# A change to a kernel

A Trainium2 kernel in raw Bass. Each change is traced through the code before it is run; then its result is given, and at the end why.

## The inputs

From the reference program:

~~~python
kernel_name = 'mk_early_fusion_d1_tok_img768_r4_5f6175'
~~~

The reference program's inputs, by name, type and shape:

~~~text
x: float32 [16, 224, 224, 3]
txt: float32 [16, 128, 192]
L0_tok_W: float32 [3840, 192]
L0_tok_b: float32 [192]
L0_attn_in_proj_w: float32 [16, 768, 192]
L0_attn_conv_w: float32 [16, 384, 1, 4]
L0_attn_conv_b: float32 [16, 384]
L0_attn_x_proj_w: float32 [16, 80, 384]
L0_attn_dt_proj_w: float32 [16, 384, 48]
L0_attn_dt_proj_b: float32 [16, 384]
L0_attn_A_log: float32 [16, 384, 16]
L0_attn_D: float32 [16, 384]
L0_attn_out_proj_w: float32 [16, 192, 384]
L0_attn_norm_w: float32 [16, 192]
L0_attn_final_norm_w: float32 [192]
L0_ffn_gate_weight: float32 [16, 192]
L0_ffn_Wg: float32 [16, 768, 192]
L0_ffn_Wu: float32 [16, 768, 192]
L0_ffn_Wd: float32 [16, 192, 768]
L0_ffn_Ws_g: float32 [384, 192]
L0_ffn_Ws_u: float32 [384, 192]
L0_ffn_Ws_d: float32 [192, 384]
~~~

## The kernel

This version passes the check below. Parts that the changes do not touch are left out, as marked.

~~~python
from contextlib import ExitStack
import numpy as np
import concourse.bass as bass
from concourse import mybir
ALU = mybir.AluOpType
ACT = mybir.ActivationFunctionType
F32 = mybir.dt.float32
BF16 = mybir.dt.bfloat16
F16 = mybir.dt.float16
I32 = mybir.dt.int32
U32 = mybir.dt.uint32
B = 16
# ... lines 13 to 17 left out
L = PATCHES + TXT
T = B * L
H = 192
HC = H // 2
I, N, R, KC, NL = 384, 16, 48, 4, 16
IT = I // 128
XROWS = 112
RB = R + 1
NQ = 4
# ... lines 27 to 33 stand in the diff
CAP = -(-T // E_N * 2)
FE, FS = 768, 384
EF, SF = FE // 128, FS // 128
CH = 8
CW = T // CH
TS = 108
TPL = L // TS
TPC = CW // TS
SL = CAP // TS
assert CAP == CW == TPC * TS and L == TPL * TS and CAP == SL * TS and CAP == 2 * L
BIAS = 32
def wait(eng, s, value):
    if not isinstance(value, int) or value > 0:
        eng.wait_ge(s, value)
# ... lines 48 to 53 left out
def reached(eng, s, count):
    if not isinstance(count, int) or count > 0:
        eng.wait_ge(s, count + BIAS)
def raise_counts(eng, *sems):
    for s in sems:
        eng.sem_inc(s, BIAS)
def embed(nc, cst, x_T, ins, raw_tables):
    patches, tok_w, tok_b, text, sel_raw, A_all = (
# ... lines 62 to 87 left out
    with ExitStack() as ctx:
        def sb(name, shape, dt=F32):
            return ctx.enter_context(nc.sbuf_tensor(name, shape, dt))
        def sem(name):
            return ctx.enter_context(nc.semaphore(name))
        w = sb("tok_w5", [HC, 5, 8, H])
# ... lines 94 to 100 stand in the diff
        s_x = [sem("s_x0"), sem("s_x1")]
        s_v = sem("s_v")
        s_mm = sem("s_mm")
        s_ev = sem("s_ev")
        s_cst = sem("s_cst")
        s_tab = sem("s_tab")
        with nc.Block() as block:
            @block.sync
            def _(sp):
                sp.dma_start(w[:, :, :, :].rearrange("p k c d -> p (k c d)"), tok_w).then_inc(s_w, 16)
                sp.dma_start(bias[:, :], tok_b).then_inc(s_w, 16)
                for i, (r, c, at, n, image) in enumerate(chunks):
                    wait(sp, s_mm, 2 * (i - 1))
# ... lines 114 to 140 left out
            def _(pe):
                pe.wait_ge(s_v, 20)
                for i, (r, c, at, n, image) in enumerate(chunks):
                    pe.wait_ge(s_x[i % 2], 16 * (i // 2 + 1))
                    for half in range(2):
                        wait(pe, s_ev, 2 * i + half - 3)
                        for kc in range(8):
# ... lines 148 to 150 left out
                            mm = pe.matmul(acc[:, 2 * (i % 2) + half, 0:n],
                                           wv[:, kc, edge_h + 2 * edge_w, half * HC:(half + 1) * HC],
                                           x_in[i % 2][:, kc, 0:n], start=(kc == 0), stop=(kc == 7))
                        mm.then_inc(s_mm, 1)
# ... lines 155 to 165 stand in the diff
                act.wait_ge(s_w, 32)
                for i, (r, c, at, n, image) in enumerate(chunks):
                    for half in range(2):
                        act.wait_ge(s_mm, 2 * i + half + 1)
                        out, shape = place(half, r, c, image)
                        src = acc[:, 2 * (i % 2) + half, 0:n]
                        if "r" in shape:
                            src = src.rearrange("p (b r c) -> p b r c", **shape)
                        elif "b" in shape:
                            src = src.rearrange("p (b c) -> p b c", **shape)
                        act.activation(out, src, ACT.Identity, bias=bias[:, half:half + 1]).then_inc(s_ev, 1)
def first_norm(nc, cst, x_T, h_rows):
    with ExitStack() as ctx:
        sq = ctx.enter_context(nc.sbuf_tensor("ln_sq", [HC, 2, L], F32))
        rs = ctx.enter_context(nc.sbuf_tensor("ln_rs", [HC, L], F32))
        ps = ctx.enter_context(nc.psum_tensor("ln_ps", [HC, 2, BANK], F32))
# ... lines 182 to 184 left out
        s_sq = ctx.enter_context(nc.semaphore("s_ln_squares"))
# ... lines 186 to 188 left out
        ones96 = cst["ones96"]
        with nc.Block() as block:
# ... lines 191 to 202 left out
            def _(pe):
                def step(b, centre=True, scale=True):
                    if centre:
                        after(pe, s_cen, 2 * b + 2)
                        for half in range(2):
                            mm = pe.matmul(ps[:, 0, 0:L], ones96[:, :], x_T[:, half, tokens(b + 1)],
                                           start=(half == 0), stop=(half == 1))
                        mm.then_inc(s_mean, 1)
                    if scale:
                        pe.wait_ge(s_sq, b + 1)
                        after(pe, s_rs, 2 * b)
                        for half in range(2):
                            mm = pe.matmul(ps[:, 1, 0:L], ones96[:, :], sq[:, half, :], start=(half == 0), stop=(half == 1))
# ... lines 216 to 219 left out
            def _(dve):
                def step(b, centre=True, scale=True):
# ... lines 222 to 227 left out
                    if scale:
                        after(dve, s_rs, 2 * b + 2)
                        for half in range(2):
                            dve.tensor_tensor(x_T[:, half, tokens(b)], x_T[:, half, tokens(b)], rs[:, :],
                                              ALU.mult).then_inc(s_out, 1)
# ... lines 233 to 236 left out
            def _(act):
                start_counts(act, s_rs)
                with act.Fori(0, B) as b:
# ... lines 240 to 242 left out
                    act.activation(sq[:, :, :], x_T[:, :, c], ACT.Square).then_inc(s_sq, 1)
                    after(act, s_var, b + 1)
                    after(act, s_out, 2 * b)
                    act.activation(rs[:, :], ps[:, 1, 0:L], ACT.Ln, bias=cst["eps"][0:HC, 0:1], scale=1.0 / H).then_inc(s_rs, 1)
                    after(act, s_rs, 2 * b + 1)
# ... lines 248 to 256 stand in the diff
        def sem(name):
            return ctx.enter_context(nc.semaphore(name))
        w_u = sb("w_u", [HC, 2, I])
# ... lines 260 to 265 left out
        A_cur = sb("A_cur", [128, IT * N])
        cb_cur = sb("cb_cur", [128, IT])
        nw_cur = sb("nw_cur", [HC, 2])
        A_all, cb_all, nw_all = params
# ... lines 270 to 272 left out
        u_raw = sb("u_raw", [128, IT, KC - 1 + L])
        u_pre = sb("u_pre", [128, IT, L])
        u_act = [sb(f"u_act{i}", [128, IT, L]) for i in range(2)]
# ... lines 276 to 294 stand in the diff
        y_ps = ps[:, 4:6, 0:YW]
        c_ps = ps[:, 6, 0:L]
        pj = ps[:, 7, 0:L]
        s_free = sem("s_free")
        s_exp = sem("s_exp")
        s_dbu = sem("s_dbu")
        s_scan = sem("s_scan")
        s_cbc = sem("s_cbc")
        s_prod = sem("s_prod")
        s_sum = sem("s_sum")
        s_skip = sem("s_skip")
        s_gate = sem("s_gate")
        s_out = sem("s_out")
        s_oev = sem("s_oev")
        s_sq = sem("s_sq")
        s_ss = sem("s_ss")
        s_lnss = sem("s_lnss")
        s_rstd = sem("s_rstd")
# ... lines 313 to 318 left out
        s_ua = sem("s_ua")
        s_xp = sem("s_xp")
        s_xpev = sem("s_xpev")
        s_dtp = sem("s_dtp")
        s_dtev = sem("s_dtev")
# ... lines 324 to 333 stand in the diff
        s_pA = sem("s_pA")
        s_pB = sem("s_pB")
# ... lines 336 to 341 stand in the diff
                                              sem("s_wd"))
        def cols(unit):
            if isinstance(unit, int):
                return slice(unit % B * L, unit % B * L + L)
            return bass.ds(unit % B * L, L)
        def layer(unit):
            return (unit if not isinstance(unit, int) else max(unit, 0)) // B
# ... lines 349 to 367 stand in the diff
            it, half, lo, hi = SKIPS[i]
            if i == 0:
                reached(pe, s_ua, u + 1)
                wait(pe, s_wd, 16 * (layer(u) + 1))
            at = half * YW + lo - it * L
            mm = pe.matmul(y_ps[:, half, lo:hi], w_d[:, it, :], u_act[par][:, it, at:at + hi - lo],
                           start=False, stop=False)
            if i == len(SKIPS) - 1:
                mm.then_inc(s_skip, 1)
        def te_z(pe, p, par, it):
            if it == 0:
                wait(pe, s_wz, 16 * (layer(p) + 1))
# ... lines 380 to 382 left out
            for c in range(2):
                mm = pe.matmul(pj, w_z[:, c, it * 128:it * 128 + 128], x_norm[par][:, c, :],
                               start=(c == 0), stop=(c == 1))
            mm.then_inc(s_z, 1)
        def te_out(pe, u, half, lone=False):
# ... lines 388 to 397 left out
            for it in range(IT):
                mm = pe.matmul(pj[0:HC, :], w_o[:, it, half * HC:(half + 1) * HC], y_gated[:, it, :],
                               start=False, stop=(it == IT - 1))
            mm.then_inc(s_out, 1)
        def te_u(pe, k, par, it, scan, b1):
# ... lines 403 to 413 left out
            for c in range(2):
                mm = pe.matmul(pj, w_u[:, c, it * 128:it * 128 + 128], x_norm[par][:, c, :],
                               start=(c == 0), stop=(c == 1))
            mm.then_inc(s_u, 1)
        def te_conv(pe, k, it):
# ... lines 419 to 423 left out
            for tap in range(KC):
                mm = pe.matmul(pj, w_cv[:, it * KC + tap, :], u_raw[:, it, tap:tap + L],
                               start=(tap == 0), stop=(tap == KC - 1))
            mm.then_inc(s_cv, 1)
        def te_ss(pe, j, b1):
# ... lines 429 to 433 left out
            for c in range(2):
                mm = pe.matmul(pj[0:HC, :], ones96[:, :], sq[:, c, :], start=(c == 0), stop=(c == 1))
            mm.then_inc(s_ss, 1)
        def te_xp(pe, k, par):
            reached(pe, s_cvev, 3 * k + 3)
            reached(pe, s_ua, k + 1)
            wait(pe, s_wx, 32 * (layer(k) + 1))
            for it in range(IT):
                mm = pe.matmul(pj[0:XROWS, :], w_x[:, it, :], u_act[par][:, it, :], start=(it == 0), stop=(it == IT - 1))
            mm.then_inc(s_xp, 1)
        def te_dt(pe, k, it):
            if it == 0:
                reached(pe, s_xpev, k + 1)
            else:
                reached(pe, s_dtev, 3 * k + it)
            pe.matmul(pj, w_dt[:, it * 128:it * 128 + 128], xp_rows[0:RB, :], start=True, stop=True).then_inc(s_dtp, 1)
# ... lines 450 to 468 stand in the diff
                    te_u(pe, k, par, n - 6, scan, b1)
                if n in (9, 10, 11) and a1:
                    te_conv(pe, k, n - 9)
                if n == 12 and a1:
# ... lines 473 to 486 stand in the diff
            act.copy(A_cur[:, :], pick(A_all, IT * N, u)).then_inc(s_pA, 1)
        def se_copy_cb(act, k):
            reached(act, s_cvev, 3 * k)
            act.copy(cb_cur[:, :], pick(cb_all, IT, k)).then_inc(s_pB, 1)
        def se_copy_nw(act, j):
            reached(act, s_xw, j)
            act.copy(nw_cur[:, :], pick(nw_all, 2, j)).then_inc(s_pN, 1)
        def se_z(act, p, it):
# ... lines 495 to 497 left out
            act.copy(z_pre[:, it, :], pj).then_inc(s_zev, 1)
        def se_out(act, u, half):
            reached(act, s_out, 2 * u + half + 1)
            act.sem_inc(s_held, 1)
# ... lines 502 to 522 left out
        def se_sq(act, j):
            reached(act, s_ss, j)
            act.sem_inc(s_held, 1)
            act.activation(sq[:, :, :], x_T[:, :, cols(j)], ACT.Square).then_inc(s_sq, 1)
        def se_log_ss(act, j):
            reached(act, s_ss, j + 1)
            reached(act, s_xn, j)
            act.activation(rstd[:, :], pj[0:HC, :], ACT.Ln, bias=cst["eps"][0:HC, 0:1], scale=1.0 / H).then_inc(s_lnss, 1)
        def se_rstd(act, j):
            reached(act, s_lnss, j + 1)
            act.activation(rstd[:, :], rstd[:, :], ACT.Exp, scale=-0.5).then_inc(s_rstd, 1)
        def se_weighted_x(act, j, par):
            reached(act, s_pN, j + 1)
            reached(act, s_z, 3 * (j - 1))
            act.sem_inc(s_held, 1)
            for c in range(2):
                ins = act.activation(x_norm[par][:, c, :], x_T[:, c, cols(j)], ACT.Copy, scale=nw_cur[:, c:c + 1])
# ... lines 540 to 573 stand in the diff
            if scan:
# ... lines 575 to 581 stand in the diff
                    se_softplus(act, p, 0)
                if n == 2:
                    act.preload_act_table_set(LOG_SET)
                    if b1:
                        se_softplus(act, p, 1)
                    se_log_ss(act, j)
                    act.preload_act_table_set(MAIN_SET)
                if n == 3:
                    se_rstd(act, j)
# ... lines 591 to 601 stand in the diff
                    se_weighted_x(act, j, other)
                if n in (6, 7) and scan:
                    se_out(act, u, n - 6)
                if n in (8, 9, 10) and a1:
# ... lines 606 to 608 left out
                if n in (11, 12, 13) and a1:
                    se_conv(act, k, n - 11)
                if n == 13 and a1:
                    se_silu(act, k, par, b1)
                if n == 14 and a1:
# ... lines 614 to 651 stand in the diff
            other = 1 - par
            for n in range(N):
# ... lines 654 to 675 stand in the diff
            pool.tensor_tensor(x_norm[par][:, :, :], x_norm[par][:, :, :],
                               rstd[:, :].unsqueeze(1).broadcast_to([HC, 2, L]), ALU.mult).then_inc(s_xn, 1)
# ... lines 678 to 703 stand in the diff
        def sp_store_b(sp, k, par):
            reached(sp, s_xpev, k + 1)
# ... lines 706 to 725 stand in the diff
            sp.dma_start(w_u[:, :, :].rearrange("p a b -> p (a b)"), at(weights["u"], HC, la)).then_inc(s_wu, 16)
        def load_wc(sp, la):
            sp.dma_start(w_cv[:, :, :].rearrange("p a b -> p (a b)"), at(weights["cv"], 128, la)).then_inc(s_wc, 16)
        def load_wd(sp, la):
            sp.dma_start(w_d[:, :, :].rearrange("p a b -> p (a b)"), at(weights["d"], 128, la)).then_inc(s_wd, 16)
        def load_wx(sp, la):
            sp.dma_start(w_x[:, :, :].rearrange("p a b -> p (a b)"), at(weights["x"], 128, la)).then_inc(s_wx, 16)
            sp.dma_start(w_dt[:, :], at(weights["dt"], RB, la)).then_inc(s_wx, 16)
        def load_wz(sp, la):
            sp.dma_start(w_z[:, :, :].rearrange("p a b -> p (a b)"), at(weights["z"], HC, la)).then_inc(s_wz, 16)
        def load_wo(sp, la):
            sp.dma_start(w_o[:, :, :].rearrange("p a b -> p (a b)"), at(weights["o"], 128, la)).then_inc(s_wo, 16)
# ... lines 738 to 746 left out
        with nc.Block() as block:
            @block.sync
            def _(sp):
# ... lines 750 to 756 left out
                with sp.Fori(0, NL) as la:
# ... lines 758 to 776 left out
                    def reload_z(q):
                        if q == 0:
                            reached(sp, s_z, 3 * (first + B))
                            sp.sem_inc(s_go, 1)
                            load_wz(sp, (la + 1) % NL)
                    def reload_d(q):
                        if q == 1:
                            reached(sp, s_skip, first + B)
                            sp.sem_inc(s_go, 1)
                            load_wd(sp, (la + 1) % NL)
                    sync_step(sp, first, 0, reload=reload_o)
# ... lines 788 to 790 left out
                            sync_step(sp, first + 2 * pair + par, par)
                    sync_step(sp, first + B - 4, 0)
                    sync_step(sp, first + B - 3, 1, reload=reload_u)
# ... lines 794 to 801 stand in the diff
                sp.wait_ge(s_wz, 16 * (NL + 1))
                sp.wait_ge(s_wd, 16 * (NL + 1))
                sp.wait_ge(s_wo, 16 * (NL + 1))
            @block.tensor
            def _(pe):
# ... lines 807 to 813 stand in the diff
                te_out(pe, UNITS, 0, lone=True)
                te_out(pe, UNITS, 1, lone=True)
# ... lines 816 to 822 stand in the diff
                all_units(scalar_step, act)
                se_dt(act, UNITS + 1, 1)
                se_dt(act, UNITS + 1, 2)
                se_out(act, UNITS, 0)
# ... lines 827 to 839 stand in the diff
                all_units(vector_step, dve)
                ve_product(dve, UNITS, -1)
                ve_gate(dve, UNITS, (UNITS - 1) % 2)
# ... lines 843 to 850 stand in the diff
                pool.memset(u_raw[:, :, 0:KC - 1], 0.0).then_inc(s_free, 1)
                pool.wait_ge(s_free, FREED)
                all_units(gpsimd_step, pool)
def shared_expert(nc, cst, x_T, h_rows, ins, n_rows, score_rows, out):
    ident, ones96 = cst["ident"], cst["ones96"]
    with ExitStack() as ctx:
        def sb(name, shape, dt=F32):
            return ctx.enter_context(nc.sbuf_tensor(name, shape, dt))
        def sem(name):
            return ctx.enter_context(nc.semaphore(name))
# ... lines 861 to 877 left out
        ps = ctx.enter_context(nc.psum_tensor("f_ps", [128, 8, BANK], F32))
# ... lines 879 to 883 left out
        s_sum = sem("f_sum")
        s_ln = sem("f_ln")
        s_sq = sem("f_sqd")
# ... lines 887 to 899 left out
        s_go = sem("f_go")
# ... lines 901 to 909 left out
        with nc.Block() as block:
# ... lines 911 to 943 left out
            def _(pe):
                def total(src, ready, count):
                    after(pe, ready, count)
                    for c in range(2):
                        mm = pe.matmul(p_sum, ones96[:, :], src[:, c, :], start=(c == 0), stop=(c == 1))
                    mm.then_inc(s_sum, 1)
                def gate_up(b, i, it):
                    after(pe, s_act, 6 * b + 2 * it)
                    j = (i + it) % 2
                    for w, p in ((w_g, p_g[j]), (w_u, p_u[j])):
                        for c in range(2):
                            mm = pe.matmul(p, w[:, c, it * 128:(it + 1) * 128], nrm[i][:, c, :],
# ... lines 956 to 1089 left out
def choose_tokens(nc, cst, ins, score_rows, index, weight):
    ident = cst["ident"]
    with ExitStack() as ctx:
        def sb(name, shape, dt=F32):
            return ctx.enter_context(nc.sbuf_tensor(name, shape, dt))
        def sem(name):
            return ctx.enter_context(nc.semaphore(name))
        same = sb("c_same", [128, 128])
        before = sb("c_before", [128, 128])
# ... lines 1099 to 1122 left out
        ps = ctx.enter_context(nc.psum_tensor("c_ps", [128, 8, BANK], F32))
# ... lines 1124 to 1130 left out
        s_sp = sem("c_split")
# ... lines 1132 to 1261 left out
def experts(nc, cst, ins, n_rows, index, weight, out):
    ident = cst["ident"]
    with ExitStack() as ctx:
        def sb(name, shape, dt=F32):
            return ctx.enter_context(nc.sbuf_tensor(name, shape, dt))
        def sem(name):
            return ctx.enter_context(nc.semaphore(name))
# ... lines 1269 to 1273 left out
        rows = [sb(f"e_rows{i}", [TS, SL, H]) for i in range(2)]
# ... lines 1275 to 1279 left out
        ps = ctx.enter_context(nc.psum_tensor("e_ps", [128, 8, BANK], F32))
# ... lines 1281 to 1293 left out
        s_go = sem("e_go")
# ... lines 1295 to 1299 left out
        with nc.Block() as block:
# ... lines 1301 to 1347 left out
            def _(pe):
                def turn(e, i, pair):
                    pe.wait_ge(s_row[i], 16 * SL * (pair + 1))
                    for t in range(SL):
                        after(pe, s_x, SL * e + t)
                        for c in range(2):
                            mm = pe.transpose(ps[0:HC, t % 2, c * TS:(c + 1) * TS], rows[i][:, t, c * HC:(c + 1) * HC],
                                              ident[0:TS, 0:TS])
                        mm.then_inc(s_tr, 1)
                def body(e, i, pair):
# ... lines 1358 to 1360 left out
                    for r in range(GU):
                        f, half = r // 2, r % 2
                        after(pe, s_act, GU * e + r)
                        for w, bank in ((w_g, 2), (w_u, 4)):
                            for c in range(2):
                                mm = pe.matmul(ps[:, bank + half, 0:L], w[i][:, c, f * 128:(f + 1) * 128],
# ... lines 1367 to 1369 left out
                    for t in range(SL):
                        after(pe, s_y, SL * e + t - 1 + SL)
                        for f in range(EF):
                            mm = pe.matmul(ps[0:TS, 6 + t % 2, 0:H], av[:, f, t * TS:(t + 1) * TS], w_d[i][:, f, :],
# ... lines 1374 to 1400 left out
            def _(dve):
                def body(e, i, pair):
                    for r in range(GU):
# ... lines 1404 to 1411 left out
                        dve.tensor_tensor(av[:, f, half * L:(half + 1) * L], gg[r % 2][:, :], ps[:, 4 + half, 0:L],
                                          ALU.mult).then_inc(s_act, 1)
                    dve.wait_ge(s_ix, 2 * e + 2)
                    after(dve, s_old, e)
                    for t in range(SL):
                        after(dve, s_dn, SL * e + t + 1 + SL)
                        dve.tensor_scalar(y[i][:, t, :], ps[0:TS, 6 + t % 2, 0:H], wt[i][:, t:t + 1], 0.5,
                                          ALU.mult, ALU.mult).then_inc(s_y, 1)
                start_counts(dve, s_act, s_gg, s_y)
                dve.sem_inc(s_act, 1)
                dve.sem_inc(s_gg, 1)
                dve.sem_inc(s_y, SL)
                pairs(dve, body)
# ... lines 1425 to 1430 stand in the diff
        def sb(name, shape, dt=F32):
# ... lines 1432 to 1438 stand in the diff
            x_T = stream.enter_context(nc.sbuf_tensor("x_T", [HC, 2, T], F32))
            with ExitStack() as scoped:
                tables = {name: scoped.enter_context(nc.sbuf_tensor("tab" + name, [rows, NL * width], F32))
                          for name, rows, width in (("A", 128, IT * N), ("cb", 128, IT), ("nw", HC, 2))}
# ... lines 1443 to 1449 stand in the diff
        choose_tokens(nc, cst, ins, score_rows, index, weight)
        experts(nc, cst, ins, n_rows, index, weight, out)
def halves(w):
    *lead, _, n = w.shape
    return np.moveaxis(w.reshape(*lead, 2, HC, n), -3, -2).reshape(*lead, HC, 2 * n)
def lay_out(a):
    x = a["x"].reshape(B, G, 2, HP, G, 2, HP, C_IN).transpose(2, 5, 3, 6, 7, 0, 1, 4)
# ... lines 1457 to 1461 left out
    patches = np.concatenate([p.reshape(HC, 8, -1) for p in parts], axis=2)
    tok_w = a["L0_tok_W"].reshape(2, HP, 2, HP, 5, C_IN, H).transpose(4, 0, 2, 1, 3, 5, 6)
    tok_w = tok_w.reshape(5, 8, HC, H).transpose(2, 0, 1, 3).reshape(HC, 5 * 8 * H)
    text = a["txt"].transpose(2, 0, 1).reshape(2, HC, B, TXT)
# ... lines 1466 to 1472 stand in the diff
        rows = np.arange(128)
        tiles[:, rows, :, :, rows] = w.reshape(NL, IT, 128, k).transpose(2, 0, 1, 3)
        return tiles
    in_T = a["L0_attn_in_proj_w"].transpose(0, 2, 1)
    xp = a["L0_attn_x_proj_w"]
    xp_pad = np.zeros((NL, XROWS, I), xp.dtype)
    xp_pad[:, 0:R], xp_pad[:, 64:64 + N], xp_pad[:, 96:96 + N] = xp[:, 0:R], xp[:, R + N:], xp[:, R:R + N]
    def k_tiles(w):
# ... lines 1481 to 1489 stand in the diff
    number = np.stack([token // 64, token % 64], axis=3).astype(f32).reshape(TS, TPC * 128 * 2)
    comb = np.array([[64, 0], [1, 0], [0, 1], [0, 1], [0, 1]], f32)
    return {
        "patches": patches, "tok_w": tok_w, "tok_b": a["L0_tok_b"].reshape(2, HC).T, "text": text,
        "tab_A": tab_A, "tab_cb": channels(a["L0_attn_conv_b"][:, :, None]),
        "tab_nw": a["L0_attn_norm_w"].reshape(NL, 2, HC).transpose(2, 0, 1).reshape(HC, NL * 2),
# ... lines 1496 to 1499 left out
        "w_dt": np.concatenate([a["L0_attn_dt_proj_w"].transpose(0, 2, 1), a["L0_attn_dt_proj_b"][:, None, :]],
                               axis=1).reshape(NL * RB, I),
        "w_o": k_tiles(a["L0_attn_out_proj_w"].transpose(0, 2, 1)).reshape(NL * 128, IT * H),
        "fw": a["L0_attn_final_norm_w"].reshape(2, HC).T,
        "w_gate": halves(a["L0_ffn_gate_weight"].T),
        "ws_g": halves(a["L0_ffn_Ws_g"].T), "ws_u": halves(a["L0_ffn_Ws_u"].T), "ws_d": k_tiles(a["L0_ffn_Ws_d"].T),
# ... lines 1506 to 1512 stand in the diff
    }
def kernel(**inputs):
    import concourse.bacc as bacc
    from concourse.bass_utils import run_bass_kernel_spmd
    nc = bacc.Bacc("TRN2", target_bir_lowering=False, num_devices=1)
    arrays = {k: np.ascontiguousarray(v) for k, v in lay_out({k: np.asarray(v) for k, v in inputs.items()}).items()}
    ins = {k: nc.dram_tensor("in_" + k, v.shape, mybir.dt.from_np(v.dtype), kind="ExternalInput").ap()
# ... lines 1520 to 1524 left out
~~~

## The check

Each version is built for the chip and then run in the instruction-level simulator with its race detector on. The run must end, and the outputs must be finite and agree with the reference within bounds. A version can fail by a data race, a semaphore race, a deadlock, NaN or inf, wrong values, a read of memory that it has not written, or a refusal by the build. The simulator fills memory that was never written with NaN and refuses most reads of bytes that still belong to an earlier tile. The race detector takes semaphore waits and drains, with what follows from them, as order. Queue order serves between TensorE's matmuls and transposes, except in the row-tile case below; on another engine it does not order a compute instruction's write after an earlier compute instruction's read, whatever the distance. It also counts as data races, when nothing orders them, two engines on one PSUM bank and 32-partition quadrant, reads included; two matmuls from different row tiles of one tiling mode into one bank and quadrant; and two Pool instructions in which different Q7 cores both read or both write the same 16 partitions, the cores being counted from each operand's start partition. A wait on an engine's compute instruction covers its earlier compute instructions. Most reads of SBUF or PSUM bytes last written under another tensor's name are refused, padding included.

## Change 1, to the kernel above

~~~diff
--- before.py
+++ after.py
@@ -27,7 +27,9 @@
 UNITS = B * NL
 BANK = 512
 YW = IT * L // 2
-RING = 4
+NR = 4
+RING = 8
+DRING = 4
 EPS = 1e-5
 HALF_ULP = 2.0 ** -24
 E_N = 16
@@ -94,7 +96,6 @@
         wv = sb("tok_wv", [HC, 8, 4, H])
         bias = sb("tok_bias", [HC, 2])
         x_in = [sb(f"patch_in{i}", [HC, 8, NX]) for i in range(2)]
-        sel_f = sb("sel_f", [80, N * 128])
         acc = ctx.enter_context(nc.psum_tensor("tok_acc", [HC, 4, BANK], F32))
         s_w = sem("s_tokw")
         s_txt = sem("s_txt")
@@ -155,11 +156,11 @@
             @block.scalar
             def _(act):
                 act.dma_start(cst["ident"][:, :], ins["ident"]).then_inc(s_cst, 16)
-                act.dma_start(sel_f[:, :], sel_raw).then_inc(s_cst, 16)
+                act.dma_start(cst["sel_c"][64:80, :, :].rearrange("p q m -> p (q m)"), sel_raw).then_inc(s_cst, 16)
+                act.dma_start(cst["fold"][:, :], ins["fold"]).then_inc(s_cst, 16)
                 for name in ("A", "cb", "nw"):
                     act.dma_start(raw_tables[name][:, :], ins["tab_" + name]).then_inc(s_cst, 16)
-                act.wait_ge(s_cst, 80)
-                act.copy(cst["sel_c"][:, :, :].rearrange("p n m -> p (n m)"), sel_f[:, :])
+                act.wait_ge(s_cst, 96)
                 act.activation(A_all[:, :], A_all[:, :], ACT.Exp).then_inc(s_tab, 1)
                 act.wait_ge(s_tab, 1)
                 act.mul(A_all[:, :], A_all[:, :], -1.0)
@@ -248,9 +249,9 @@
                     act.activation(rs[:, :], rs[:, :], ACT.Exp, scale=-0.5).then_inc(s_rs, 1)
 MAIN_SET = "exp_and_others"
 LOG_SET = "natural_log"
-FREED = 2 + RING + 2 + 1 + 1 + RING + 2 + 1 + 1
-def run_layers(nc, cst, x_T, params, weights, b_rows):
-    ident, ones96, sel_c = cst["ident"], cst["ones96"], cst["sel_c"]
+FREED = 2 + RING + 1 + 1 + 2 + 1 + 1
+def run_layers(nc, cst, x_T, params, weights, b_rows, dt_rows, dtu_rows):
+    ident, ones96, sel_c, fold = cst["ident"], cst["ones96"], cst["sel_c"], cst["fold"]
     with ExitStack() as ctx:
         def sb(name, shape, dt=F32):
             return ctx.enter_context(nc.sbuf_tensor(name, shape, dt))
@@ -276,19 +277,17 @@
         z_pre = sb("z_pre", [128, IT, L])
         z_act = [sb(f"z_act{i}", [128, IT, L]) for i in range(2)]
         xp_rows = sb("xp_rows", [XROWS, L])
-        dt_pos = sb("dt_pos", [128, IT, L])
         exp_x = sb("exp_x", [128, IT, L])
-        log_w = sb("log_w", [128, IT, L])
         one_e = sb("one_e", [128, IT, L])
-        c_rest = sb("c_rest", [48, L])
-        c_split = [sb(f"c_split{i}", [80, L], BF16) for i in range(2)]
-        dt = [sb(f"dt{i}", [128, IT, L]) for i in range(2)]
-        dtu = [sb(f"dtu{i}", [128, IT, L]) for i in range(2)]
+        c_rows = [sb(f"c_rows{i}", [80, L]) for i in range(2)]
+        dt = sb("dt", [128, IT, L])
+        dtu = sb("dtu", [128, IT, L])
+        dt_rep = sb("dt_rep", [128, NR, IT, L])
+        dtu_rep = sb("dtu_rep", [128, NR, IT, L])
         y_gated = sb("y_gated", [128, IT, L])
-        b_bc = sb("b_bc", [128, N, L])
-        dbu = [sb(f"dbu{i}", [128, IT, L]) for i in range(RING)]
+        b_rep = sb("b_rep", [128, NQ, L])
+        dbu = [sb(f"dbu{i}", [128, IT, L]) for i in range(DRING)]
         h = [sb(f"h{i}", [128, IT, L]) for i in range(RING)]
-        hc = [sb(f"hc{i}", [128, IT, L]) for i in range(RING)]
         ps = ctx.enter_context(nc.psum_tensor("ps", [128, 8, BANK], F32))
         ps_flat = ps[:, :, :].rearrange("p b c -> p (b c)")
         decay = [ps_flat[:, 0:IT * L], ps_flat[:, 2 * BANK:2 * BANK + IT * L]]
@@ -324,10 +323,7 @@
         s_sp = sem("s_sp")
         s_d1 = sem("s_d1")
         s_dt = sem("s_dt")
-        s_chi = sem("s_chi")
-        s_cr = sem("s_cr")
-        s_cmid = sem("s_cmid")
-        s_clo = sem("s_clo")
+        s_cq = sem("s_cq")
         s_z = sem("s_z")
         s_zev = sem("s_zev")
         s_za = sem("s_za")
@@ -336,6 +332,9 @@
         s_pN = sem("s_pN")
         s_bst = sem("s_bst")
         s_bq = [sem(f"s_bq{q}") for q in range(NQ)]
+        s_dst = [sem("s_dst_dt"), sem("s_dst_dtu")]
+        s_dtr = [sem(f"s_dtr{r}") for r in range(NR)]
+        s_dur = [sem(f"s_dur{r}") for r in range(NR)]
         s_held = sem("s_held")
         s_go = sem("s_go")
         s_wu, s_wx, s_wz, s_wo, s_wc, s_wd = (sem("s_wu"), sem("s_wx"), sem("s_wz"), sem("s_wo"), sem("s_wc"),
@@ -349,19 +348,20 @@
         def pick(table, width, unit):
             la = layer(unit) % NL
             return table[:, la * width:(la + 1) * width] if isinstance(la, int) else table[:, bass.ds(la * width, width)]
-        def te_bcast(pe, u, par, n):
-            if n == 0:
-                reached(pe, s_clo, u + 1)
-            reached(pe, s_prod, 16 * u + n + 1)
-            pe.matmul(c_ps, sel_c[:, n, :], c_split[par][:, :], start=True, stop=True).then_inc(s_cbc, 1)
-        def te_sum(pe, u, n):
-            reached(pe, s_prod, 16 * u + n + 2)
-            if n == 0:
+        def te_bcast(pe, u, par, q):
+            if q == 0:
+                reached(pe, s_cq, u + 1)
+            reached(pe, s_prod, 16 * u + 4 * q + 1)
+            pe.matmul(c_ps, sel_c[64:80, q, :], c_rows[par][64:80, :], start=True, stop=True).then_inc(s_cbc, 1)
+        def te_sum(pe, u, q):
+            reached(pe, s_prod, 16 * u + 4 * q + 5)
+            if q == 0:
                 reached(pe, s_gate, u + 1)
-            src = hc[n % RING][:, :, :].rearrange("p i t -> p (i t)")
             for half in range(2):
-                mm = pe.matmul(y_ps[:, half, :], ident[:, :], src[:, half * YW:(half + 1) * YW],
-                               start=(n == 0), stop=(n % N == N - 1))
+                for r in range(NR):
+                    src = h[(4 * q + r) % RING][:, :, :].rearrange("p i t -> p (i t)")
+                    mm = pe.matmul(y_ps[32 * r:32 * r + 32, half, :], fold[:, :], src[:, half * YW:(half + 1) * YW],
+                                   start=(q == 0), stop=(q % NQ == NQ - 1))
             mm.then_inc(s_sum, 1)
         SKIPS = ((0, 0, 0, L), (1, 0, L, YW), (1, 1, 0, 2 * L - YW), (2, 1, 2 * L - YW, YW))
         def te_skip(pe, u, par, i):
@@ -450,19 +450,19 @@
         def tensor_step(pe, u, par, scan=True, a1=True, b1=True):
             p, k, j = u + 1, u + 2, u + 3
             for n in range(N):
-                if scan:
-                    te_bcast(pe, u, par, n)
-                    if n != 1:
-                        te_sum(pe, u, n - 1)
+                if scan and n % 4 == 1:
+                    te_bcast(pe, u, par, n // 4)
+                if scan and n == 1:
+                    te_sum(pe, u, -1)
+                if scan and n in (6, 10, 14):
+                    te_sum(pe, u, n // 4 - 1)
                 if n == 0:
                     te_ss(pe, j, b1)
                 if n in (1, 2, 3) and b1:
                     te_z(pe, p, 1 - par, n - 1)
-                if n == 1 and scan:
-                    te_sum(pe, u, 0)
-                if n in (2, 3) and scan:
-                    te_skip(pe, u, par, 2 * n - 4)
-                    te_skip(pe, u, par, 2 * n - 3)
+                if n in (8, 9) and scan:
+                    te_skip(pe, u, par, 2 * n - 16)
+                    te_skip(pe, u, par, 2 * n - 15)
                 if n in (4, 5) and scan:
                     te_out(pe, u, n - 4)
                 if n in (6, 7, 8) and a1:
@@ -473,14 +473,15 @@
                     te_xp(pe, k, par)
                 if n in (13, 14, 15) and a1:
                     te_dt(pe, k, n - 13)
-        def se_decay(act, u, par, n):
-            if n == 0:
-                reached(act, s_dt, 3 * u + 2)
+        def se_decay(act, u, s):
+            if s == 0:
                 reached(act, s_pA, u + 1)
-            reached(act, s_scan, 16 * u + n - 1)
+            if s < NR:
+                wait(act, s_dtr[s], 16 * (u + 1))
+            reached(act, s_scan, 16 * u + s - 1)
             for it in range(IT):
-                ins = act.activation(decay[n % 2][:, it * L + 1:(it + 1) * L], dt[par][:, it, 1:L], ACT.Exp,
-                                     scale=A_cur[:, it * N + n:it * N + n + 1])
+                ins = act.activation(decay[s % 2][:, it * L + 1:(it + 1) * L], dt_rep[:, s % NR, it, 1:L], ACT.Exp,
+                                     scale=A_cur[:, it * N + s:it * N + s + 1])
             ins.then_inc(s_exp, 1)
         def se_copy_A(act, u):
             reached(act, s_exp, 16 * u)
@@ -540,34 +541,30 @@
             ins.then_inc(s_xw, 1)
         def se_xp(act, k):
             reached(act, s_xp, k + 1)
-            reached(act, s_cr, k)
             wait(act, s_bst, 16 * k)
             act.activation(xp_rows[:, :], pj[0:XROWS, :], ACT.Identity, bias=ident[0:XROWS, R:R + 1]).then_inc(s_xpev, 1)
         def se_dt(act, k, it):
             reached(act, s_dtp, 3 * k + it + 1)
             if it == 0:
                 reached(act, s_sp, 3 * k)
-                reached(act, s_dt, 3 * k - 2)
+                wait(act, s_dst[0], 16 * k)
             act.activation(exp_x[:, it, :], pj, ACT.Abs)
-            act.activation(dt_pos[:, it, :], pj, ACT.Relu).then_inc(s_dtev, 1)
+            act.activation(dt[:, it, :], pj, ACT.Relu).then_inc(s_dtev, 1)
         def se_softplus(act, p, step):
             if step == 0:
                 reached(act, s_dtev, 3 * p + 3)
                 act.activation(exp_x[:, :, :], exp_x[:, :, :], ACT.Exp, scale=-1.0).then_inc(s_sp, 1)
             elif step == 1:
                 reached(act, s_sp, 3 * p + 1)
-                reached(act, s_dt, 3 * p - 1)
-                act.activation(log_w[:, :, :], exp_x[:, :, :], ACT.Ln, bias=cst["one"][:, 0:1]).then_inc(s_sp, 1)
+                wait(act, s_dst[1], 16 * p)
+                act.activation(dtu[:, :, :], exp_x[:, :, :], ACT.Ln, bias=cst["one"][:, 0:1]).then_inc(s_sp, 1)
             else:
                 reached(act, s_d1, p)
                 act.activation(one_e[:, :, :], exp_x[:, :, :], ACT.Identity, bias=cst["one"][:, 0:1]).then_inc(s_sp, 1)
-        def se_chi(act, p, par):
+        def se_c_rows(act, p, par):
             reached(act, s_xpev, p + 1)
-            reached(act, s_cbc, 16 * p - 16)
-            act.copy(c_split[par][64:80, :], xp_rows[64:80, :]).then_inc(s_chi, 1)
-        def se_cmid(act, p, par):
-            reached(act, s_cr, p + 1)
-            act.copy(c_split[par][32:48, :], c_rest[32:48, :]).then_inc(s_cmid, 1)
+            reached(act, s_cbc, 4 * p - 4)
+            act.copy(c_rows[par][64:80, :], xp_rows[64:80, :]).then_inc(s_cq, 1)
         def scalar_step(act, u, par, scan=True, a1=True, b1=True):
             p, k, j = u + 1, u + 2, u + 3
             other = 1 - par
@@ -575,7 +572,7 @@
                 se_copy_A(act, u)
             for n in range(N):
                 if scan:
-                    se_decay(act, u, par, n)
+                    se_decay(act, u, n)
                 if n in (0, 1) and b1:
                     se_dt(act, p, n + 1)
                 if n == 1 and b1:
@@ -591,11 +588,9 @@
                     se_copy_nw(act, j)
                 if n == 3 and b1:
                     se_softplus(act, p, 2)
-                    se_chi(act, p, other)
+                    se_c_rows(act, p, other)
                 if n in (3, 4, 5) and b1:
                     se_z(act, p, n - 3)
-                if n == 5 and b1:
-                    se_cmid(act, p, other)
                 if n == 5 and a1:
                     se_copy_cb(act, k)
                 if n == 6:
@@ -614,38 +609,30 @@
                     se_xp(act, k)
                 if n == 15 and a1:
                     se_dt(act, k, 0)
-        def ve_scan(dve, u, n):
-            reached(dve, s_exp, 16 * u + n + 1)
-            reached(dve, s_dbu, 16 * u + n + 1)
-            reached(dve, s_prod, 16 * u + n - 2)
-            dve.tensor_tensor_scan(h[n % RING][:, :, :].rearrange("p i t -> p (i t)"), decay[n % 2],
-                                   dbu[n % RING][:, :, :].rearrange("p i t -> p (i t)"),
+        def ve_scan(dve, u, s):
+            reached(dve, s_exp, 16 * u + s + 1)
+            reached(dve, s_dbu, 16 * u + s + 1)
+            if s % 4 == 0:
+                reached(dve, s_sum, 4 * u + s // 4 - 1)
+            dve.tensor_tensor_scan(h[s % RING][:, :, :].rearrange("p i t -> p (i t)"), decay[s % 2],
+                                   dbu[s % DRING][:, :, :].rearrange("p i t -> p (i t)"),
                                    0.0, ALU.mult, ALU.add).then_inc(s_scan, 1)
-        def ve_product(dve, u, n):
-            reached(dve, s_cbc, 16 * u + n + 1)
-            reached(dve, s_scan, 16 * u + n + 1)
-            reached(dve, s_sum, 16 * u + n - 2)
-            dve.tensor_tensor(hc[n % RING][:, :, :], h[n % RING][:, :, :],
+        def ve_product(dve, u, s):
+            if s % 4 == 0:
+                reached(dve, s_cbc, 4 * u + s // 4 + 1)
+            reached(dve, s_scan, 16 * u + s + 1)
+            dve.tensor_tensor(h[s % RING][:, :, :], h[s % RING][:, :, :],
                               c_ps.unsqueeze(1).broadcast_to([128, IT, L]), ALU.mult).then_inc(s_prod, 1)
         def ve_gate(dve, u, par):
-            reached(dve, s_sum, 16 * u + 1)
+            reached(dve, s_sum, 4 * u + 1)
             reached(dve, s_za, u)
             reached(dve, s_out, 2 * u)
             dve.tensor_tensor(y_gated[:, :, :].rearrange("p i t -> p (i t)").rearrange("p (a b) -> p a b", a=2),
                               y_ps, z_act[par][:, :, :].rearrange("p i t -> p (i t)").rearrange("p (a b) -> p a b", a=2),
                               ALU.mult).then_inc(s_gate, 1)
-        def ve_c_rest(dve, p, par):
-            reached(dve, s_chi, p + 1)
-            reached(dve, s_clo, p)
-            dve.tensor_tensor(c_rest[32:48, :], xp_rows[64:80, :], c_split[par][64:80, :],
-                              ALU.subtract).then_inc(s_cr, 1)
-        def ve_c_low(dve, p, par):
-            reached(dve, s_cmid, p + 1)
-            dve.tensor_tensor(c_split[par][0:16, :], c_rest[32:48, :], c_split[par][32:48, :],
-                              ALU.subtract).then_inc(s_clo, 1)
         def ve_log_error(dve, p):
             reached(dve, s_sp, 3 * p + 3)
-            dve.scalar_tensor_tensor(out=log_w[:, :, :], in0=one_e[:, :, :], scalar=-1.0, in1=log_w[:, :, :],
+            dve.scalar_tensor_tensor(out=dtu[:, :, :], in0=one_e[:, :, :], scalar=-1.0, in1=dtu[:, :, :],
                                      op0=ALU.add, op1=ALU.subtract).then_inc(s_d1, 1)
         def vector_step(dve, u, par, scan=True, a1=True, b1=True):
             p = u + 1
@@ -654,22 +641,19 @@
                 if scan:
                     ve_scan(dve, u, n)
                     ve_product(dve, u, n - 1)
-                if n == 1 and scan:
+                if n == 2 and scan:
                     ve_gate(dve, u, other)
-                if n == 3 and b1:
-                    ve_c_rest(dve, p, other)
                 if n == 4 and b1:
                     ve_log_error(dve, p)
-                if n == 6 and b1:
-                    ve_c_low(dve, p, other)
-        def ge_dbu(pool, u, par, n):
-            if n == 0:
-                reached(pool, s_dt, 3 * (u + 1))
-            if n % (N // NQ) == 0:
-                wait(pool, s_bq[n // (N // NQ)], 16 * (u + 1))
-            reached(pool, s_scan, 16 * u + n - 3)
-            pool.tensor_tensor(dbu[n % RING][:, :, :], dtu[par][:, :, :],
-                               b_bc[:, n, :].unsqueeze(1).broadcast_to([128, IT, L]), ALU.mult).then_inc(s_dbu, 1)
+        def ge_dbu(pool, u, s):
+            q, r = s // NR, s % NR
+            if s < NR:
+                wait(pool, s_dur[r], 16 * (u + 1))
+            if r == 0:
+                wait(pool, s_bq[q], 16 * (u + 1))
+            reached(pool, s_scan, 16 * u + s + 1 - DRING)
+            pool.tensor_tensor(dbu[s % DRING][:, :, :], dtu_rep[:, r, :, :],
+                               b_rep[:, q, :].unsqueeze(1).broadcast_to([128, IT, L]), ALU.mult).then_inc(s_dbu, 1)
         def ge_x_norm(pool, j, par):
             reached(pool, s_rstd, j + 1)
             reached(pool, s_xw, j + 1)
@@ -678,26 +662,24 @@
         def ge_dt(pool, p, par, step):
             if step == 0:
                 reached(pool, s_sp, 3 * p + 1)
-                reached(pool, s_exp, 16 * p - 16)
-                pool.tensor_tensor(dt[par][:, :, :], dt_pos[:, :, :], exp_x[:, :, :], ALU.add).then_inc(s_dt, 1)
+                pool.tensor_tensor(dt[:, :, :], dt[:, :, :], exp_x[:, :, :], ALU.add).then_inc(s_dt, 1)
             elif step == 1:
                 reached(pool, s_dt, 3 * p + 1)
                 reached(pool, s_d1, p + 1)
-                pool.tensor_tensor(dt[par][:, :, :], dt[par][:, :, :], log_w[:, :, :], ALU.subtract).then_inc(s_dt, 1)
+                pool.tensor_tensor(dt[:, :, :], dt[:, :, :], dtu[:, :, :], ALU.subtract).then_inc(s_dt, 1)
             else:
                 reached(pool, s_dt, 3 * p + 2)
                 reached(pool, s_ua, p + 1)
-                pool.tensor_tensor(dtu[par][:, :, :], dt[par][:, :, :], u_act[par][:, :, :], ALU.mult).then_inc(s_dt, 1)
+                pool.tensor_tensor(dtu[:, :, :], dt[:, :, :], u_act[par][:, :, :], ALU.mult).then_inc(s_dt, 1)
         def gpsimd_step(pool, u, par, scan=True, a1=True, b1=True):
             p = u + 1
             for n in range(N):
                 if scan:
-                    ge_dbu(pool, u, par, n)
-                if n == 2 and b1:
+                    ge_dbu(pool, u, n)
+                if n == 5 and b1:
                     ge_dt(pool, p, 1 - par, 0)
-                if n == 6 and b1:
+                if n == 7 and b1:
                     ge_dt(pool, p, 1 - par, 1)
-                if n == 8 and b1:
                     ge_dt(pool, p, 1 - par, 2)
                 if n == 10:
                     ge_x_norm(pool, u + 3, 1 - par)
@@ -706,20 +688,57 @@
             for q in range(NQ):
                 wait(sp, s_bq[q], 16 * (k - 1))
             sp.dma_start(b_rows[par], xp_rows[96:112, :]).then_inc(s_bst, 16)
+        def sp_load_b(sp, u, par, q):
+            reached(sp, s_dbu, 16 * u + 4 * (q + 1))
+            sp.sem_inc(s_go, 1)
+            wait(sp, s_bst, 16 * (u + 2))
+            sp.dma_start(b_rep[:, q, :], b_rows[1 - par, 4 * q:4 * q + 4, :].unsqueeze(1).broadcast_to([4, 32, L])
+                         ).then_inc(s_bq[q], 16)
+        def sp_store_dt(sp, p, which):
+            reached(sp, s_dt, 3 * p + 2 + which)
+            sp.sem_inc(s_go, 1)
+            for s in (s_dur if which else s_dtr):
+                wait(sp, s, 16 * p)
+            src, rows = ((dt, dt_rows), (dtu, dtu_rows))[which]
+            sp.dma_start(rows, src[:, :, :].rearrange("p i t -> p (i t)")).then_inc(s_dst[which], 16)
+        def sp_load_dt(sp, u, r):
+            reached(sp, s_exp, 16 * u + 12 + r + 1)
+            sp.sem_inc(s_go, 1)
+            wait(sp, s_dst[0], 16 * (u + 2))
+            sp.dma_start(dt_rep[:, r, :, :].rearrange("p i t -> p (i t)"),
+                         dt_rows[32 * r:32 * r + 32, :].unsqueeze(0).broadcast_to([4, 32, IT * L])).then_inc(s_dtr[r], 16)
+        def sp_load_dtu(sp, u, r):
+            reached(sp, s_dbu, 16 * u + 12 + r + 1)
+            sp.sem_inc(s_go, 1)
+            wait(sp, s_dst[1], 16 * (u + 2))
+            sp.dma_start(dtu_rep[:, r, :, :].rearrange("p i t -> p (i t)"),
+                         dtu_rows[32 * r:32 * r + 32, :].unsqueeze(0).broadcast_to([4, 32, IT * L])).then_inc(s_dur[r], 16)
         def sync_step(sp, u, par, scan=True, a1=True, b1=True, reload=None):
+            p = u + 1
             for q in range(NQ):
-                if b1:
-                    reached(sp, s_dbu, 16 * u + (q + 1) * (N // NQ))
-                    sp.sem_inc(s_go, 1)
-                    wait(sp, s_bst, 16 * (u + 2))
-                    nq = N // NQ
-                    sp.dma_start(b_bc[:, q * nq:(q + 1) * nq, :].rearrange("p n t -> p (n t)"),
-                                 b_rows[1 - par, q * nq:(q + 1) * nq, :].rearrange("n t -> (n t)").partition_broadcast(128)
-                                 ).then_inc(s_bq[q], 16)
-                if reload:
+                if b1 and q < 3:
+                    sp_load_b(sp, u, par, q)
+                if b1 and q == 1:
+                    sp_store_dt(sp, p, 0)
+                    sp_store_dt(sp, p, 1)
+                if reload and q < 2:
                     reload(q)
-                if q == 2 and a1:
-                    sp_store_b(sp, u + 2, par)
+            if b1:
+                for r in range(NR):
+                    sp_load_dtu(sp, u, r)
+                sp_load_b(sp, u, par, 3)
+                for r in range(2):
+                    sp_load_dt(sp, u, r)
+            if reload:
+                reload(2)
+            if b1:
+                sp_load_dt(sp, u, 2)
+            if a1:
+                sp_store_b(sp, u + 2, par)
+            if b1:
+                sp_load_dt(sp, u, 3)
+            if reload:
+                reload(3)
         def at(weight, rows, la):
             return weight[la * rows:(la + 1) * rows] if isinstance(la, int) else weight[bass.ds(la * rows, rows)]
         def load_wu(sp, la):
@@ -794,8 +813,8 @@
                     sync_step(sp, first + B - 2, 0, reload=reload_z)
                     sync_step(sp, first + B - 1, 1, reload=reload_d)
                 sp.wait_ge(s_bst, 16 * (UNITS + 2))
-                for q in range(NQ):
-                    sp.wait_ge(s_bq[q], 16 * (UNITS + 1))
+                for s in s_bq + s_dtr + s_dur + s_dst:
+                    sp.wait_ge(s, 16 * (UNITS + 1))
                 sp.wait_ge(s_wu, 16 * (NL + 1))
                 sp.wait_ge(s_wc, 16 * (NL + 1))
                 sp.wait_ge(s_wx, 32 * (NL + 1))
@@ -807,7 +826,7 @@
                 raise_counts(pe, s_skip, s_cbc, s_sum, s_u, s_cv, s_out, s_ss, s_xp, s_dtp, s_z)
                 pe.wait_ge(s_free, FREED)
                 for half in range(2):
-                    pe.matmul(y_ps[:, half, :], ident[:, :], hc[0][:, :, :].rearrange("p i t -> p (i t)")[:, 0:YW],
+                    pe.matmul(y_ps[:, half, :], ident[:, :], h[0][:, :, :].rearrange("p i t -> p (i t)")[:, 0:YW],
                               start=True, stop=False)
                 all_units(tensor_step, pe)
                 te_sum(pe, UNITS, -1)
@@ -816,7 +835,7 @@
             @block.scalar
             def _(act):
                 raise_counts(act, s_xw, s_exp, s_pA, s_pB, s_pN, s_ur, s_cvev, s_ua, s_za, s_xpev, s_dtev, s_sp,
-                             s_chi, s_cmid, s_oev, s_sq, s_lnss, s_rstd, s_zev)
+                             s_cq, s_oev, s_sq, s_lnss, s_rstd, s_zev)
                 act.preload_act_table_set(MAIN_SET)
                 act.wait_ge(s_free, FREED)
                 se_sq(act, 0)
@@ -827,13 +846,11 @@
                 se_out(act, UNITS, 1)
             @block.vector
             def _(dve):
-                raise_counts(dve, s_scan, s_prod, s_gate, s_d1, s_cr, s_clo)
+                raise_counts(dve, s_scan, s_prod, s_gate, s_d1)
                 for d in decay:
                     dve.memset(d, 0.0).then_inc(s_free, 1)
                 for i in range(RING):
                     dve.memset(h[i][:, :, :], 0.0).then_inc(s_free, 1)
-                for i in range(2):
-                    dve.memset(c_split[i][:, :], 0.0).then_inc(s_free, 1)
                 dve.memset(c_ps, 0.0).then_inc(s_free, 1)
                 dve.memset(y_ps, 0.0).then_inc(s_free, 1)
                 dve.wait_ge(s_free, FREED)
@@ -843,8 +860,6 @@
             @block.gpsimd
             def _(pool):
                 raise_counts(pool, s_dbu, s_dt, s_xn)
-                for i in range(RING):
-                    pool.memset(hc[i][:, :, :], 0.0).then_inc(s_free, 1)
                 for i in range(2):
                     pool.memset(z_act[i][:, :, :], 0.0).then_inc(s_free, 1)
                 pool.memset(y_gated[:, :, :], 0.0).then_inc(s_free, 1)
@@ -1425,6 +1440,8 @@
 def program(nc, ins, out):
     h_rows = nc.dram_tensor("h_rows", (HC, 2 * T), F32, kind="Internal").ap()
     b_rows = nc.dram_tensor("b_rows", (2, N, L), F32, kind="Internal").ap()
+    dt_rows = nc.dram_tensor("dt_rows", (128, IT * L), F32, kind="Internal").ap()
+    dtu_rows = nc.dram_tensor("dtu_rows", (128, IT * L), F32, kind="Internal").ap()
     n_rows = nc.dram_tensor("n_rows", (T, H), F32, kind="Internal").ap()
     score_rows = nc.dram_tensor("score_rows", (E_N, T), F32, kind="Internal").ap()
     with ExitStack() as ctx:
@@ -1432,7 +1449,7 @@
             return ctx.enter_context(nc.sbuf_tensor(name, shape, dt))
         cst = {
             "ident": sb("ident", [128, 128]), "ones96": sb("ones96", [HC, HC]),
-            "sel_c": sb("sel_c", [80, N, 128], BF16), "eps": sb("eps", [128, 1]),
+            "sel_c": sb("sel_c", [80, NQ, 128]), "fold": sb("fold", [128, 32]), "eps": sb("eps", [128, 1]),
             "one": sb("one", [128, 1]),
         }
         with ExitStack() as stream:
@@ -1443,7 +1460,8 @@
                 embed(nc, cst, x_T, ins, tables)
                 first_norm(nc, cst, x_T, h_rows)
                 weights = {k: ins["w_" + k] for k in ("u", "z", "cv", "x", "dt", "d", "o")}
-                run_layers(nc, cst, x_T, [tables[k] for k in ("A", "cb", "nw")], weights, b_rows)
+                run_layers(nc, cst, x_T, [tables[k] for k in ("A", "cb", "nw")], weights, b_rows, dt_rows,
+                           dtu_rows)
             shared_expert(nc, cst, x_T, h_rows, ins, n_rows, score_rows, out)
         index = sb("index", [TS, E_N * SL], U32)
         weight = sb("weight", [TS, E_N * SL])
@@ -1466,7 +1484,7 @@
     def channels(w):
         return w.reshape(NL, IT, 128, -1).transpose(2, 0, 3, 1).reshape(128, -1)
     conv = a["L0_attn_conv_w"].reshape(NL, I, KC)
-    tab_A = a["L0_attn_A_log"].reshape(NL, IT, 128, N).transpose(2, 0, 1, 3).reshape(128, -1)
+    tab_A = a["L0_attn_A_log"].reshape(NL, IT, NR, 32, NQ, 4).transpose(5, 3, 0, 1, 4, 2).reshape(128, -1)
     def on_diagonal(w):
         k = w.shape[2]
         tiles = np.zeros((NL, 128, IT, k, 128), w.dtype)
@@ -1481,9 +1499,9 @@
         *lead, k, n = w.shape
         return np.moveaxis(w.reshape(*lead, k // 128, 128, n), -3, -2).reshape(*lead, 128, k // 128 * n)
     f32 = np.float32
-    sel = np.zeros((80, N, 128), f32)
+    sel = np.zeros((N, NQ, 4, 32), f32)
     for n in range(N):
-        sel[[n, 32 + n, 64 + n], n, :] = 1
+        sel[n, n // 4, n % 4, :] = 1
     e_of, c_of = np.arange(128) // CH, np.arange(128) % CH
     same = (e_of[:, None] == e_of[None, :])
     token = (c_of[None, None, :] * CW + np.arange(TPC)[None, :, None] * TS + np.arange(TS)[:, None, None])
@@ -1506,7 +1524,7 @@
         "we_g": halves(a["L0_ffn_Wg"].transpose(0, 2, 1)).reshape(E_N * HC, 2 * FE),
         "we_u": halves(a["L0_ffn_Wu"].transpose(0, 2, 1)).reshape(E_N * HC, 2 * FE),
         "we_d": k_tiles(a["L0_ffn_Wd"].transpose(0, 2, 1)).reshape(E_N * 128, EF * H),
-        "ident": np.eye(128, dtype=f32), "sel_c": sel.reshape(80, N * 128),
+        "ident": np.eye(128, dtype=f32), "sel_c": sel.reshape(N, NQ * 128), "fold": np.tile(np.eye(32, dtype=f32), (4, 1)),
         "same": same.astype(f32), "before": (same & (c_of[:, None] < c_of[None, :])).astype(f32),
         "iota": np.broadcast_to(np.arange(1, CAP + 1), (TS, CAP)).astype(np.float16),
         "number": number, "comb": comb,
~~~

### Trace

1. The diff, in order.
   - Constants: `NR = 4`, `RING = 8`, `DRING = 4`.
   - embed: `sel_f` goes, `sel_c` becomes fp32 loaded at partitions 64:80, `fold` is loaded, and the `s_cst` wait goes from 80 to 96.
   - run_layers buffers: `hc`, `c_split`, `c_rest`, `dt_pos`, `log_w` and `b_bc` go. `c_rows`, `dt_rep`, `dtu_rep` and `b_rep` arrive, `h` doubles, and `dt`/`dtu` become single.
   - Semaphores: `s_cq`, `s_dst`, `s_dtr` and `s_dur` replace four C-split ones.
   - PE: `te_bcast` and `te_sum` run four times a unit, and `te_sum` writes 32-partition strips. `te_skip` moves to n = 8, 9.
   - ACT: `se_decay` reads `dt_rep`; softplus writes `dtu`; `se_c_rows` is new.
   - DVE: `ve_scan` takes over the `s_sum` wait; the product runs in place in `h`; the gate moves to n = 2.
   - Pool: `ge_dbu` reads `dtu_rep` and `b_rep`; the `dt` steps move to n = 5 and 7.
   - SP: stores and loads of `dt`, `dtu` and B go through DRAM.
   - Host: `tab_A`, `sel` and `fold` are rearranged.

2. Layout. Does the new partition scheme agree end to end? `tab_A` uses `transpose(5, 3, 0, 1, 4, 2)`, so a partition is n4*32 + c and a column is it*16 + 4q + r, matching `it * N + s` with s = 4q + r. `dt_rep[:, r]` holds rows 32r..32r+31 four times. `b_rep[:, q]` holds state 4q + n4. `fold` sums the four copies into strip 32r. The values agree.

3. Space. IT = 3 gives 12L bytes per `[128, IT, L]` tile. Of the changed tiles, the old version had `dt_pos`, `log_w`, four of `dt`/`dtu`, and twelve of `dbu`/`h`/`hc`: 18 tiles. It also had `b_bc` at 64L, `c_rest` at 4L and `c_split` at 4L, for 288L. The new version has 2 + 8 + 4 + 8 = 22 tiles, `b_rep` at 16L and `c_rows` at 8L, also 288L. `sel_c` falls from 4096 to 2048 bytes and `fold` adds 128. There is no growth.

4. Start-up. FREED = 2+8+1+1+2+1+1 = 16. The increments are two `decay`, eight `h`, `c_ps`, `y_ps`, two `z_act`, `y_gated` and `u_raw`: 16. The first `te_sum(0, -1)` reads h[4..7], which are zeroed. `c_rows` is written and read only at 64:80, so its unwritten rows are never touched.

5. Strips in PSUM. `y_ps[32 * r:32 * r + 32, half, :]` with K = 128 uses column tiles of one row span. The Trainium skill states that on trn2 `first_mm` clears bits per bank and per 32-partition quadrant written, so the start of strip r leaves the other strips' bits alone. `te_skip` at n = 8 follows `te_sum(u, 0)` at n = 6, so it adds. YW must fit one bank, and its size is unchanged.

6. Product counts. At n = 0, `ve_product(dve, u, -1)` comes first, so product s of unit u is count 16u+s+2. `te_sum` q needs product 4q+3, which is 16u+4q+5, as written. `te_bcast` q may overwrite `c_ps` after product 4q-1, which is 16u+4q+1, as written. Both are right.

7. Sum counts. Within a unit the order is `te_sum` -1 (n = 1), 0 (n = 6), 1 (n = 10), 2 (n = 14). So `te_sum(u, q)` brings `s_sum` to 4u+q+2. `ve_gate` needs group -1, which is 4u+1, as written. `te_sum(u, 0)` waits for `s_gate` u+1, so the gate's read of `y_ps` is protected.

8. Does `ve_scan` wait long enough before reusing `h`? Scan s = 4q writes h[4q % 8], last held by s-8, in group q-2. That group's read is finished at count 4u+(q-2)+2 = 4u+q. The code waits `reached(dve, s_sum, 4 * u + s // 4 - 1)`, which is 4u+q-1, covering only group q-3. The old product wait, `16 * u + n - 2` for slot n-4, fits the same numbering exactly, so the new one is one short. Another path might still order the two.

9. q = 1, s = 4: `te_sum(u, -1)` read h[4..7] and is count 4u+1. The scan's own wait is 4u, but `ve_gate` at n = 2 has already waited for 4u+1 on DVE. This reuse is closed by the gate.

10. q = 2, u = 0, s = 8: the scan writes h[0]. `te_sum(0, 0)`, PE step n = 6, reads h[0..3] and makes `s_sum` 2; the scan waits for 1. The other paths into the scan are these.
    - DVE: the last `s_cbc` wait is in product 4, for `te_bcast` 1 at PE n = 5, before the sum at n = 6. Product 8, which waits for `te_bcast` 2, comes after scan 8.
    - ACT: `s_exp` 9 comes from decay 8. Printed ACT waits on PE before it include `se_out` halves at n = 6, 7, from `te_out` at PE n = 4, 5, again before n = 6. The step at ACT n = 8, whose body is left out, stands after decay 8.
    - Pool: `ge_dbu` 8 waits for `s_bq[2]`, loaded a unit earlier, and `s_scan`. Its `ge_dt` steps wait for `s_sp`, `s_d1` and `s_ua`, coming from earlier PE work.

    Nothing printed orders PE's read of h[0] before DVE's write.

11. q = 0 of unit u ≥ 1: scan 0 writes h[0], read by `te_sum(u-1, 2)` at n = 14, count 4u; the wait is 4u-1. `te_dt(k, 1)` follows that sum, but its consumer `se_dt(act, p, n + 1)` stands after decay 0 in ACT's n = 0. `te_bcast` 3 and `te_dt(k, 0)` are at n = 13. This is the same hole.

12. Would the sum always be finished in time? `te_sum(0, 0)` becomes ready at product 3, several DVE steps before scan 8, so values may well come out right. That is timing, not order: the detector counts waits, and PE and DVE are separate engines.

13. Remaining places. `dt` reuse: `wait(act, s_dst[0], 16 * k)` covers the store of unit k-1. `dtu` reuse: `wait(act, s_dst[1], 16 * p)`. `dt_rep` reuse: `s_exp` 16u+12+r+1 is the last decay on slot r. `dbu` reuse: `s_scan` 16u+s-3 covers scan s-4. DRAM rows: the stores wait for all four loads at 16p. SP's order shows no cycle: apart from the reloads, its last waits are on decay 15 and `s_xpev`, which need nothing from later loads. The acceptance of the `[4, 32, ...]` source against a 128-row destination is not stated by the Trainium skill; the element counts match.

14. Weighing. Layout, space, start-up and the DRAM handshakes hold. The `s_sum` threshold in `ve_scan` is one group short, first at u = 0, s = 8, and no printed wait makes up for it. The forecast is a data race on h[0] in SBUF, between PE's read in `te_sum(0, 0)` and DVE's scan.

Verdict before the run: it fails with a data race (chance of passing: 7 in 100).

### Result

The version failed with a data race.

~~~text
RaceCondition: Single-core race (core 0)
WRITE(dt) without proper synchronization with prior op READ(dt) which is Pool instruction #14, but this WRITE is only synchronized with Pool instructions through #13.
Prior Instruction I-3230 :  PL TensorTensor wait:S[s_ua]>=33 out=[dt.float32@dtu_set:[[972, 128], [1, 972]]] in=[dt.float32@dt_set:[[972, 128], [1, 972]], dt.float32@u_act0_set:[[972, 128], [1, 972]]] op=AluOpType.mult  update:S[s_dt]++1
Current Instruction I-2279 : ACT Activation out=[dt.float32@dt_set:[[972, 128], [1, 324]]] in=[dt.float32@ps_set+3584:[[4096, 128], [1, 324]], 0, 1, 0] func=ActivationFunctionType.Relu  update:S[s_dtev]++1
~~~

## Trying a fix

The message pairs `se_dt`'s Relu into `dt`, wanting an order after Pool #14, with Pool's multiply reading `dt` and `u_act0`: step 2 of `ge_dt` for p = 0, since `s_ua` 33 is 1 + BIAS. The Relu is likely k = 1. Its wait `s_dst[0]` 16k follows a store that itself waits only for `s_dt` 3(k-1)+2 = 3k-1, Pool #13; step 2 makes the count 3k. Making `dt` single set this off. The repair must supply `s_dt` 3k before the first Relu, keeping the store's wait; `se_dt` is the place, as the store need not wait for the multiply. The same slip, one count short, stands in `ve_scan`: group q-2 ends at `s_sum` 4u+q, as steps 8, 10 and 11 found.

~~~diff
--- before.py
+++ after.py
@@ -548,4 +548,5 @@
             if it == 0:
                 reached(act, s_sp, 3 * k)
+                reached(act, s_dt, 3 * k)
                 wait(act, s_dst[0], 16 * k)
             act.activation(exp_x[:, it, :], pj, ACT.Abs)
@@ -614,5 +615,5 @@
             reached(dve, s_dbu, 16 * u + s + 1)
             if s % 4 == 0:
-                reached(dve, s_sum, 4 * u + s // 4 - 1)
+                reached(dve, s_sum, 4 * u + s // 4)
             dve.tensor_tensor_scan(h[s % RING][:, :, :].rearrange("p i t -> p (i t)"), decay[s % 2],
                                    dbu[s % DRING][:, :, :].rearrange("p i t -> p (i t)"),
~~~

The Relu now follows Pool's last read of `dt`, and each scan group follows PE's read of its `h` slots. The multiply comes at Pool n = 7, before ACT n = 15. Scan 4q waits for a sum that needs product 4q-5, already issued, so no printed cycle arises. The next `s_sum` increment needs product 4q-1, after that wait. No space is added. The remaining risk is a hidden fault in left-out waits around the moved gate and skips. Chance of passing: 87 in 100.

The patched version passed the check.

The pass confirms that the patched version holds in the build and simulator; it was not run on a chip. The `s_dt` wait cures the named race. It gives up only the overlap of Abs and Relu with the multiply, and where decay 15 precedes Relu it likely adds no order. Making the `dt` store wait for `s_dt` 3p + 3 would also serve. No run tested the `s_sum` hunk alone.

## Why change 1 failed

The rule comes from the code and the message: a wait on a store gives order after the store itself and after what its issuing queue had waited for before it, not by itself after another engine's later compute instruction.

Before the change, Relu wrote `dt_pos`, which step 2 never read, and `dt` had two buffers. After the change, in scanning units, decay 15 waits for scan 13, which needs `dbu` 13, issued after step 2, so the hole is likely only at start-up; the body of `all_units` is not printed.

On a chip the engines run independently, as the Trainium skill states, so Relu could overwrite `dt` during the multiply (not run).

The trace in hindsight. The forecast of a data race was right, but not for the cause that was reported: step 14 expected "a data race on h[0]", whereas the message names `dt`, Pool read against ACT write.

Step 13 lost it. Its "`wait(act, s_dst[0], 16 * k)` covers the store of unit k-1" is true, but it tested the store only and never listed Pool's step 2 as a second reader of `dt`. Step 14's claim that start-up and the DRAM handshakes hold is false for the same reason.

Steps 8 to 11 count the groups correctly, and the patched version waits for `4 * u + s // 4`. No run shows that fault alone; the path search in step 10 also rested partly on left-out ACT lines. The pass settles the operand doubt in step 13 for the build and simulator.

To carry over. When a double buffer becomes single and its reuse wait is moved to a DMA store's semaphore, list every reader of the buffer and check that each is ordered before the overwrite, through what the store waited for or through another wait, including in start-up steps where the scan chain is absent.
